# A change to a kernel

A Trainium2 kernel in raw Bass. Each change is traced through the code before it is run; then its result is given, and at the end why.

## The inputs

From the reference program:

~~~python
kernel_name = 'mk_flamingo_gated_d1_seqx_r8_5f47f2'
~~~

The reference program's inputs, by name, type and shape:

~~~text
x: float32 [16, 128, 256]
ctx_1024: float32 [16, 128, 128]
fside_BxSx2_0: float32 [16, 128, 2]
g_xattn: float32 [1]
g_ffn: float32 [1]
L0_xattn_Wq: float32 [256, 256]
L0_xattn_Wkv: float32 [128, 512]
L0_xattn_Wout: float32 [256, 256]
L0_xattn_bout: float32 [256]
L0_ffn_Wg: float32 [8, 256, 256]
L0_ffn_Wu: float32 [8, 256, 256]
L0_ffn_Wd: float32 [8, 256, 256]
L0_ffn_Ga: float32 [2, 256, 64]
L0_ffn_Gb: float32 [2, 64, 256]
L0_ffn_Ua: float32 [2, 256, 64]
L0_ffn_Ub: float32 [2, 64, 256]
L0_ffn_Da: float32 [2, 256, 64]
L0_ffn_Db: float32 [2, 64, 256]
L0_ffn_Wr: float32 [256, 8]
L0_ffn_temperature: float32 [1]
~~~

## The kernel

This version passes the check below. Parts that the changes do not touch are left out, as marked.

~~~python
import math
from contextlib import ExitStack
import concourse.bass as bass
from concourse import mybir
F32 = mybir.dt.float32
F32R = mybir.dt.float32r
F16 = mybir.dt.float16
I32 = mybir.dt.int32
ALU = mybir.AluOpType
ACT = mybir.ActivationFunctionType
AX_X = mybir.AxisListType.X
# ... lines 12 to 17 stand in the diff
    DK = D // P
    HEADS, HD = 32, 8
    QUAD = 4
    GROUPS = HEADS // QUAD
    ROWS = P // QUAD
    UNITS = 8
    UH = HEADS // UNITS
    AV = UNITS // 2
    NE, WCOLS = Wexp.shape[0], Wexp.shape[2]
    F = WCOLS // (3 * DK)
    FK = F // P
    NL, R = GaT.shape[0], GaT.shape[1]
    PARTS = [slice(0, 4), slice(4, 16)]
    SPLIT_STEPS = (0, 1, 2, B - 3, B - 2, B - 1)
    PW_ORDER = (1, 0, 2)
    TG = 4
    NG = B // TG
    GT = TG * P
    SCALE = 1.0 / math.sqrt(HD)
    EPS = 1e-5
    TWO_PI = 2.0 * math.pi
    PI2_HI = 6.28125
# ... lines 40 to 44 left out
    assert T == P and D == HEADS * HD and WCOLS == 6 * 256 and NL == 2 and B % 4 == 0
    ctx = ExitStack()
    with ctx:
        def sb(name, shape, dt=F32):
            return ctx.enter_context(nc.sbuf_tensor(name, shape, dt))
        def sem(name):
            return ctx.enter_context(nc.semaphore(name))
# ... lines 52 to 90 left out
        QR = sb("QR", [P, D])
        KA = sb("KA", [P, D])
        KB = sb("KB", [P, D])
        KR = sb("KR", [P, D])
        QS = sb("QS", [P, 2, HEADS, ROWS], F16)
        KS = sb("KS", [P, HEADS, ROWS], F16)
        KT = sb("KT", [P, GROUPS * P], F16)
        KP = sb("KP", [P, 2, QUAD, GROUPS, P], F16)
        QTA = sb("QTA", [P, GROUPS, P], F16)
        QTB = sb("QTB", [P, GROUPS, P], F16)
# ... lines 101 to 124 left out
        PS = ctx.enter_context(nc.psum_tensor("PS", [P, 8, 512], F32))
# ... lines 126 to 128 left out
        OUT_BANK = [6, 4]
        LORA_BANK = [2, 3, 0, 1, 5, 6]
        TBANK = PS[:, 4, :]
        TB16 = PS[:, 4, :].bitcast(F16)
        YBANK = PS[:, 5, :]
        OBANK = PS[:, 6, :]
        HBANK = PS[:, 7, :]
        d_x = [sem(f"d_x{i}") for i in range(4)]
        d_ws = [sem(f"d_ws{i}") for i in range(2)]
        d_ctx = [sem(f"d_ctx{i}") for i in range(2)]
        d_pw = [sem(f"d_pw{i}") for i in range(3)]
        d_gate, d_pos, d_lora, d_const, d_late = [
            sem(n) for n in ("d_gate", "d_pos", "d_lora", "d_const", "d_late")]
        zeroed, tanh_done, inv_temp, tgb_done = sem("zeroed"), sem("tanh_done"), sem("inv_temp"), sem("tgb_done")
        angles, trig, neg_sin = sem("angles"), sem("trig"), sem("neg_sin")
        stats1, guess1, rstd1 = sem("stats1"), sem("guess1"), sem("rstd1")
        pw_hi, pw_lo = sem("pw_hi"), sem("pw_lo")
        lora_ps, lora_added = sem("lora_ps"), sem("lora_added")
        wh_done, wl_done = sem("wh_done"), sem("wl_done")
        h_ready, hT_ps, hT_hi, hT_lo, q_ps = sem("h_ready"), sem("hT_ps"), sem("hT_hi"), sem("hT_lo"), sem("q_ps")
        xb_done = sem("xb_done")
        c_hi, c_lo, kv_ps, v_raw, v_done = sem("c_hi"), sem("c_lo"), sem("kv_ps"), sem("v_raw"), sem("v_done")
# ... lines 151 to 157 stand in the diff
        p2_ps, exp_done, av_ps = sem("p2_ps"), sem("exp_done"), sem("av_ps")
        o_sb = sem("o_sb")
        oT_ps, sums_inv, attn, aT_ps = sem("oT_ps"), sem("sums_inv"), sem("attn"), sem("aT_ps")
        a_hi, a_lo, proj_ps, x1_done = sem("a_hi"), sem("a_lo"), sem("proj_ps"), sem("x1_done")
        ln2 = sem("ln2")
        LN2, NEWTON = 8, 12
        newton2 = sem("newton2")
        h2_ready, h2T_ps, h2_hi, h2_lo = sem("h2_ready"), sem("h2T_ps"), sem("h2_hi"), sem("h2_lo")
        rt_ps, rt_sb, rtT_ps, rtT_sb = sem("rt_ps"), sem("rt_sb"), sem("rtT_ps"), sem("rtT_sb")
        r_pool, r_act, r_dve = sem("r_pool"), sem("r_act"), sem("r_dve")
        g_ps, u_ps, silu_done, m_done = sem("g_ps"), sem("u_ps"), sem("silu_done"), sem("m_done")
        CREDIT = 2 * TG
        mh_done, ml_done, d_ps, acc_done, d_out = sem("mh_done"), sem("ml_done"), sem("d_ps"), sem("acc_done"), sem("d_out")
        block = ctx.enter_context(nc.Block())
        def pipeline(eng, step):
            for i in (-2, -1, 0, 1, 2):
                step(i, i % 2)
            with eng.Fori(0, (B - 6) // 2) as half:
                i = eng.snap(2 * half + 3)
                step(i, 1)
                step(i + 1, 0)
            for i in range(B - 3, B):
                step(i, i % 2)
        def live(b):
            return not isinstance(b, int) or 0 <= b < B
        @block.sync
        def _(sp):
# ... lines 185 to 206 left out
            def spread_k(b, par):
                sp.wait_ge(kT_sb, b + 1)
                if has(b, 2):
                    sp.wait_ge(p2_ps, UNITS * (b - 1))
                if isinstance(b, int) and b < 2:
# ... lines 212 to 228 left out
        def _(pool):
            nc.gpsimd.memset(C15[:], 1.5)
            nc.gpsimd.memset(KS[:], 0.0).then_inc(zeroed, 1)
            nc.gpsimd.memset(QS[:], 0.0).then_inc(zeroed, 1)
            nc.gpsimd.memset(VA[:], 0.0).then_inc(zeroed, 1)
            pool.wait_ge(zeroed, 3)
            nc.gpsimd.memset(KS[:, :, 24], -1.0).then_inc(zeroed, 1)
# ... lines 236 to 245 left out
            def c_low(b):
                pool.wait_ge(c_hi, b + 1)
                if has(b, 1):
# ... lines 249 to 256 left out
            def rotate(b, terms, ta, tb, rot, hi, lo, done):
                pool.wait_ge(terms, 3 * (b + 1))
                if has(b, 1):
# ... lines 260 to 262 left out
            def low16(b, rot, S, at, hi, lo):
                pool.wait_ge(hi, b + 1)
                r = rot[:].rearrange("p (h d) -> p h d", d=HD)
                nc.gpsimd.tensor_tensor(S[:, :, at:at + HD], r, S[:, :, 0:HD], ALU.subtract).then_inc(lo, 1)
            def clear_max(b, par):
                if has(b, 2):
                    pool.wait_ge(qmT_ps, 2 * (b - 1))
                else:
                    pool.wait_ge(zeroed, 2)
                nc.gpsimd.tensor_tensor(QS[:, par, :, 24], KS[:, :, 25], KS[:, :, 25], ALU.add).then_inc(m_zero, 1)
            def newton(b):
                y, v, t = NW2[:, 2:3], NW2[:, 4:5], NW2[:, 3:4]
                pool.wait_ge(ln2, LN2 * (b + 1))
                if has(b, 1):
# ... lines 277 to 285 left out
            def v_place(b, par):
                pool.wait_ge(v_raw, b + 1)
                if has(b, 2):
                    pool.wait_ge(av_ps, AV * (b - 1))
                zero = KS[:, 0:16, 25:26].unsqueeze(2).to_broadcast([P, 16, 2, HD])
                nc.gpsimd.tensor_tensor(VA[:, par].rearrange("p n (s c) -> p n s c", s=2)[:, :, :, 0:HD],
                                        VRAW.rearrange("p (n s c) -> p n s c", s=2, c=HD), zero,
                                        ALU.add).then_inc(v_done, 1)
            def front(b, par):
                rotate(b, k_terms, KA, KB, KR, k_hi, k_lo, k_rot)
                clear_max(b, par)
                rotate(b, q_terms, QA, QB, QR, q_hi, q_lo, q_rot)
                low16(b, KR, KS, HD, k_hi, k_lo)
                low16(b, QR, QS[:, par], 2 * HD, q_hi, q_lo)
                if not isinstance(b, int) or b >= 2:
# ... lines 301 to 306 left out
                v, y, t = NW1[:, 0, s], RS1[:, s], NW1[:, 2, s]
                n = NEWTON * part
                pool.wait_ge(guess1, 3 * (part + 1))
                for k in range(3):
                    for o, a, c in ((t, y, y), (t, t, v), (t, t, None), (y, y, t)):
                        if n > NEWTON * part:
                            pool.wait_ge(rstd1, n)
                        if c is None:
                            nc.gpsimd.tensor_scalar(o, a, -0.5, 1.5, ALU.mult, ALU.add).then_inc(rstd1, 1)
                        else:
                            nc.gpsimd.tensor_tensor(o, a, c, ALU.mult).then_inc(rstd1, 1)
                        n += 1
            def low_third(e, n):
                c = slice(512 * n, 512 * (n + 1))
                pool.wait_ge(wh_done, 3 * e + n + 1)
                nc.gpsimd.tensor_tensor(WL[:, e, c], WS[:, e, c], WH[:, e, c].bitcast(F32),
                                        ALU.subtract).then_inc(wl_done, 1)
            def split_expert(e, slot):
                for n in range(3):
                    c = slice(512 * n, 512 * (n + 1))
                    nc.gpsimd.tensor_scalar(WH[:, slot, c], WS[:, slot, c], 1.0, None, ALU.mult).then_inc(wh_done, 1)
                    pool.wait_ge(wh_done, 3 * e + n + 1)
# ... lines 329 to 335 stand in the diff
                    project_low(1)
# ... lines 337 to 345 stand in the diff
                    nc.gpsimd.tensor_scalar(TGB[:], BOUT[:], TG2[:, 0:1], None, ALU.mult).then_inc(tgb_done, 1)
                    add_bias(0)
                    add_bias(1)
                if live(i - 1):
                    newton(i - 1)
                if isinstance(i, int) and i in SPLIT_STEPS[:-1]:
                    low_third(*divmod(SPLIT_STEPS.index(i), 3))
            def router(lo, hi, rp, ra, rd, between=None):
                cnt = [rp]
                s = slice(lo, hi)
                n = hi - lo
                def did(ins):
                    cnt[0] += 1
                    ins.then_inc(r_pool, 1)
                    pool.wait_ge(r_pool, cnt[0])
                th, sig, dist, zone, tmp, e1, e3, w = [RT[:, k, s, :] for k in range(8)]
                gt, eq = RC[:, 0, s], RC[:, 1, s]
                diff = gt
                wsum, none, some, fsum = [RV[:, k, s] for k in range(4)]
                def wide(v):
                    return v.unsqueeze(2).to_broadcast([P, n, NE])
                if rp == 0:
# ... lines 368 to 410 left out
        def _(act):
# ... lines 412 to 415 left out
            def project_high(n):
                if n == 3:
                    act.wait_ge(d_late, 48)
                    nc.scalar.activation(RWH[:], RW[:], ACT.Copy).then_inc(pw_hi, 1)
                else:
                    act.wait_ge(d_pw[PW_ORDER[n]], 16)
                    nc.scalar.activation(PWH[:, PW_ORDER[n], :], PW[:, PW_ORDER[n], :], ACT.Copy).then_inc(pw_hi, 1)
# ... lines 423 to 425 left out
            def c_high(b):
                if has(b, 1):
                    act.wait_ge(kv_ps, b)
                    act.wait_ge(c_lo, b)
                else:
                    act.wait_ge(d_ctx[0], 16)
                if isinstance(b, int) and b == CTX0 // P:
                    act.wait_ge(d_ctx[1], 16)
                nc.scalar.activation(CH[:], CTX[:, bass.ds(b * P, P)], ACT.Copy).then_inc(c_hi, 1)
            def hT_high(b):
                act.wait_ge(hT_ps, b + 1)
                if has(b, 1):
                    act.wait_ge(q_ps, b)
                    act.wait_ge(hT_lo, b)
                nc.scalar.activation(HTH[:], HBANK[:, 0:D], ACT.Copy).then_inc(hT_hi, 1)
            def v_evac(b):
                act.wait_ge(k_terms, 3 * (b + 1))
                if has(b, 1):
                    act.wait_ge(v_done, b)
                nc.scalar.activation(VRAW, TBANK[:, D:2 * D], ACT.Copy).then_inc(v_raw, 1)
            def k_evac(b):
                act.wait_ge(kT_ps, b + 1)
                if has(b, 1):
                    act.wait_ge(kp_dma, 16 * QUAD * b)
                nc.scalar.activation(KT[:], TB16, ACT.Copy).then_inc(kT_sb, 1)
            def q_evac(b):
# ... lines 452 to 458 stand in the diff
                    act.wait_ge(p2_ps, UNITS * (b - 1) + 4 * (half + 1))
                s = slice(GROUPS // 2 * half, GROUPS // 2 * (half + 1))
                nc.scalar.activation(QTB[:, s, :].rearrange("p g n -> p (g n)"), TB16[:, 512 * half:512 * (half + 1)],
                                     ACT.Copy).then_inc(qmT_sb, 1)
            def exps(b, u):
                act.wait_ge(p2_ps, UNITS * b + u + 1)
                if has(b, 1) or u >= 4:
                    act.wait_ge(av_ps, AV * b + u // 2 - 1)
                nc.scalar.activation(E[:, u % 4, :], LT[u % 2], ACT.Exp, scale=SCALE).then_inc(exp_done, 1)
            def o_evac(b):
                act.wait_ge(av_ps, AV * (b + 1))
                if has(b, 1):
                    act.wait_ge(oT_ps, b)
                nc.scalar.activation(OS[:], OBANK, ACT.Copy).then_inc(o_sb, 1)
            def a_high(b):
                act.wait_ge(aT_ps, b + 1)
                if has(b, 1):
                    act.wait_ge(proj_ps, b)
                    act.wait_ge(a_lo, b)
                nc.scalar.activation(ATH[:], YBANK[:, 0:D], ACT.Copy).then_inc(a_hi, 1)
            def h2_high(b):
                act.wait_ge(h2T_ps, b + 1)
                nc.scalar.activation(H2H[:, :, bass.ds(b * P, P)],
                                     YBANK[:, 0:D].rearrange("p (k n) -> p k n", k=DK), ACT.Copy).then_inc(h2_hi, 1)
# ... lines 483 to 489 stand in the diff
                if Bk:
                    exps(b, 0)
                    qm_evac(b, 1)
# ... lines 493 to 527 stand in the diff
                if isinstance(i, int) and i in SPLIT_STEPS:
                    k = SPLIT_STEPS.index(i)
                    act.wait_ge(lora_added, k + 1)
                    c = slice(512 * (k % 3), 512 * (k % 3 + 1))
                    nc.scalar.activation(WH[:, k // 3, c], WS[:, k // 3, c], ACT.Copy).then_inc(wh_done, 1)
            def router_tanh(lo, hi):
                s = slice(lo, hi)
                act.wait_ge(rtT_sb, hi // TG)
                act.wait_ge(inv_temp, 2)
                nc.scalar.activation(RT[:, 0, s, :], LG[:, s, :], ACT.Tanh, scale=HIT[:, 1:2]).then_inc(r_act, 1)
            def router_exps(lo, hi, rp, ra):
                s = slice(lo, hi)
                act.wait_ge(r_pool, rp + 5)
                nc.scalar.activation(RT[:, 2, s, :], RT[:, 1, s, :], ACT.Abs).then_inc(r_act, 1)
                act.wait_ge(r_act, ra + 2)
                nc.scalar.activation(RT[:, 5, s, :], RT[:, 2, s, :], ACT.Exp, scale=-1.0 / 0.1).then_inc(r_act, 1)
                nc.scalar.activation(RT[:, 6, s, :], RT[:, 2, s, :], ACT.Exp, scale=-1.0 / 0.3).then_inc(r_act, 1)
            pipeline(act, step)
            def silu(n, c):
                act.wait_ge(g_ps, FK * n + c + 1)
                if has(n, 1):
                    act.wait_ge(m_done, FK * (n - 1) + c + 1)
                nc.scalar.activation(SIL[:, c, :], PS[:, c, :], ACT.Silu).then_inc(silu_done, 1)
            def mid_high(n, c, par):
                act.wait_ge(m_done, FK * n + c + 1)
                if has(n, 2):
                    act.wait_ge(d_ps, n - 1)
                    act.wait_ge(ml_done, FK * (n - 2) + c + 1)
                nc.scalar.activation(MH[:, par, c, :], MID[:, c, :], ACT.Copy).then_inc(mh_done, 1)
# ... lines 557 to 583 left out
        def _(dve):
# ... lines 585 to 624 left out
            def norm1(b):
                dve.wait_ge(rstd1, NEWTON if isinstance(b, int) and b < PARTS[1].start else 2 * NEWTON)
                if has(b, 1):
# ... lines 628 to 630 left out
            def hT_low(b):
                dve.wait_ge(hT_hi, b + 1)
                if has(b, 1):
                    dve.wait_ge(q_ps, b)
                nc.vector.tensor_tensor(HTL[:], HBANK[:, 0:D], HTH[:].bitcast(F32), ALU.subtract).then_inc(hT_lo, 1)
            def rope(b, bank, ready, ta, tb, rot, terms):
                dve.wait_ge(ready, b + 1)
                if has(b, 1):
                    dve.wait_ge(rot, b)
                src = bank.rearrange("p (h a c) -> p h a c", h=HEADS, a=4)
                da = ta[:].rearrange("p (h a c) -> p h a c", h=HEADS, a=4)
                db = tb[:].rearrange("p (h a c) -> p h a c", h=HEADS, a=4)
                sin, cos, nsin = [TRIG[:, k, bass.ds(b, 1), :] for k in range(3)]
                nc.vector.tensor_tensor(da, src, cos.unsqueeze(3).to_broadcast([P, HEADS, 4, 2]),
                                        ALU.mult).then_inc(terms, 1)
                nc.vector.tensor_tensor(db[:, :, :, 0], src[:, :, :, 1], nsin.to_broadcast([P, HEADS, 4]),
                                        ALU.mult).then_inc(terms, 1)
                nc.vector.tensor_tensor(db[:, :, :, 1], src[:, :, :, 0], sin.to_broadcast([P, HEADS, 4]),
                                        ALU.mult).then_inc(terms, 1)
            def high16(b, rot, S, gap, done, hi, free, back, per):
                dve.wait_ge(done, b + 1)
                if has(b, back):
                    dve.wait_ge(free, per * (b - back + 1))
                else:
                    dve.wait_ge(zeroed, 4)
# ... lines 656 to 661 stand in the diff
                    dve.wait_ge(qT_ps, b + 1)
                nc.vector.tensor_reduce(QS[:, par, UH * u:UH * (u + 1), 24],
                                        LM[u % 2].rearrange("p (h n) -> p h n", h=UH),
                                        AX_X, ALU.max).then_inc(max_done, 1)
            def divide(b):
                dve.wait_ge(oT_ps, b + 1)
                o = YBANK.rearrange("p (n c) -> p n c", c=ROWS)
                if has(b, 1):
                    dve.wait_ge(attn, b)
                nc.vector.reciprocal(RSUM[:], o[:, :, 16:18]).then_inc(sums_inv, 1)
                dve.wait_ge(sums_inv, b + 1)
                if has(b, 1):
                    dve.wait_ge(aT_ps, b)
                nc.vector.tensor_tensor(AT[:].rearrange("p (n s c) -> p n s c", s=2, c=HD),
                                        o[:, :, 0:16].rearrange("p n (s c) -> p n s c", s=2),
                                        RSUM[:].unsqueeze(3).to_broadcast([P, HEADS // 2, 2, HD]),
                                        ALU.mult).then_inc(attn, 1)
            def a_low(b):
                dve.wait_ge(a_hi, b + 1)
                nc.vector.tensor_tensor(ATL[:], YBANK[:, 0:D], ATH[:].bitcast(F32), ALU.subtract).then_inc(a_lo, 1)
            def residual(b):
                dve.wait_ge(proj_ps, b + 1)
                dve.wait_ge(xb_done, b + 1)
                nc.vector.scalar_tensor_tensor(X[:, bass.ds(b, 1), :], YBANK[:, 0:D].unsqueeze(1), TG2[:, 0:1],
                                               X[:, bass.ds(b, 1), :], ALU.mult, ALU.add).then_inc(x1_done, 1)
# ... lines 687 to 699 stand in the diff
                nc.vector.tensor_scalar(NW2[:, 0:1], MV2[:, 1:2], EPS, None, ALU.add).then_inc(ln2, 1)
                dve.wait_ge(ln2, LN2 * b + 5)
# ... lines 702 to 707 stand in the diff
            def norm2(b):
                dve.wait_ge(newton2, NEWTON * (b + 1))
                if has(b, 1):
                    dve.wait_ge(h2T_ps, b)
                nc.vector.tensor_scalar(H2[:].unsqueeze(1), X[:, bass.ds(b, 1), :], MV2[:, 0:1], NW2[:, 2:3],
                                        ALU.subtract, ALU.mult).then_inc(h2_ready, 1)
            def h2_low(b):
                dve.wait_ge(h2_hi, b + 1)
                part = (slice(None), slice(None), bass.ds(b * P, P))
                nc.vector.tensor_tensor(H2L[part], YBANK[:, 0:D].rearrange("p (k n) -> p k n", k=DK),
                                        H2H[part].bitcast(F32), ALU.subtract).then_inc(h2_lo, 1)
            def add_lora(k):
                e, n = divmod(k, 3)
                if n == 0:
                    dve.wait_ge(d_ws[e], 16)
                dve.wait_ge(lora_ps, k + 1)
                w = WS[:, e, 512 * n:512 * (n + 1)]
                nc.vector.tensor_tensor(w, w, PS[:, LORA_BANK[k], :], ALU.add).then_inc(lora_added, 1)
            def logits_evac(g):
                dve.wait_ge(rt_ps, g + 1)
                if g:
                    dve.wait_ge(rtT_ps, g)
                else:
                    dve.wait_ge(kp_dma, 16 * QUAD * B)
                nc.vector.tensor_copy(RTS[:], RT_BANKS[g][0][0:NE, :]).then_inc(rt_sb, 1)
            def logits_place(g):
                dve.wait_ge(rtT_ps, g + 1)
                nc.vector.tensor_copy(LG[:, TG * g:TG * (g + 1), :].rearrange("p b e -> p (b e)"),
                                      RT_BANKS[g][1][:, 0:TG * NE]).then_inc(rtT_sb, 1)
# ... lines 737 to 761 stand in the diff
                    a_low(t)
# ... lines 763 to 787 stand in the diff
                if isinstance(i, int):
                    if i == -2:
                        stats1_part(1)
                        add_lora(0)
                        add_lora(1)
                    if i == -1:
                        for k in range(2, 6):
                            add_lora(k)
                        dve.wait_ge(d_gate, 48)
                        nc.vector.reciprocal(HIT[:, 0:1], TEMP[:]).then_inc(inv_temp, 1)
                        dve.wait_ge(inv_temp, 1)
                        nc.vector.tensor_scalar(HIT[:, 1:2], HIT[:, 0:1], 0.5, None, ALU.mult).then_inc(inv_temp, 1)
            def router_ranks(lo, hi, rp):
                s = slice(lo, hi)
                dve.wait_ge(r_pool, rp + 10)
                nc.vector.tensor_reduce(RT[:, 4, s, :], RC[:, 0, s], AX_X, ALU.add).then_inc(r_dve, 1)
            def router_sums(lo, hi, rp, rd):
                s = slice(lo, hi)
                e3, w, wsum, fsum, raw = RT[:, 6, s, :], RT[:, 7, s, :], RV[:, 0, s], RV[:, 3, s], RV[:, 4, s]
                dve.wait_ge(r_pool, rp + 13)
                nc.vector.tensor_reduce(wsum, w, AX_X, ALU.add).then_inc(r_dve, 1)
                nc.vector.tensor_reduce(raw, e3, AX_X, ALU.add).then_inc(r_dve, 1)
# ... lines 810 to 824 left out
            def mid_product(n, c):
                dve.wait_ge(silu_done, FK * n + c + 1)
                dve.wait_ge(u_ps, FK * n + c + 1)
                if has(n, 1):
# ... lines 829 to 831 left out
            def mid_low(n, c, par):
                dve.wait_ge(mh_done, FK * n + c + 1)
                if has(n, 2):
                    dve.wait_ge(d_ps, n - 1)
                nc.vector.tensor_tensor(ML[:, par, c, :], MID[:, c, :], MH[:, par, c, :].bitcast(F32),
                                        ALU.subtract).then_inc(ml_done, 1)
            def mid(n, par):
                for c in range(FK):
                    mid_product(n, c)
                for c in range(FK):
                    mid_low(n, c, par)
            def accumulate(n, e, g, par):
                dve.wait_ge(d_ps, n + 1)
                if has(n, NG):
                    dve.wait_ge(acc_done, CREDIT + TG * (n - NG + 1))
                else:
                    dve.wait_ge(r_pool, 42 if g == NG - 1 else 21)
                for k in range(TG):
                    tile = TG * g + k
                    o = PS[:, OUT_BANK[par]:OUT_BANK[par] + 2, :].rearrange("p a (c d) -> p (a c) d", c=2)[:, k, :]
                    nc.vector.scalar_tensor_tensor(X[:, tile, :], o, WT[:, tile, bass.ds(e, 1)], X[:, tile, :],
                                                   ALU.mult, ALU.add).then_inc(acc_done, 1)
            divide(B - 1)
            norm2(B - 2)
# ... lines 856 to 861 stand in the diff
            mid_low(0, 0, 0)
            norm2(B - 1)
            mid_low(0, 1, 0)
            h2_low(B - 1)
            mid_product(1, 0)
            mid_product(1, 1)
            logits_evac(NG - 1)
            logits_place(NG - 1)
            router_ranks(0, B - TG, 0)
            mid_low(1, 0, 1)
            mid_low(1, 1, 1)
            router_sums(0, B - TG, 0, 0)
            router_total(0, B - TG, 0, 0)
            accumulate(0, 0, 0, 0)
            mid(2, 0)
            accumulate(1, 0, 1, 1)
            mid(3, 1)
            accumulate(2, 0, 2, 0)
            router_ranks(B - TG, B, 21)
            mid(4, 0)
            router_sums(B - TG, B, 21, 8)
# ... lines 883 to 895 left out
        def _(pe):
# ... lines 897 to 902 left out
                    last = mm(PS[:, LORA_BANK[k], F * j:F * (j + 1)], LORA_A[:, n, e, P * j:P * (j + 1)],
                              LORA_B[:, n, e, :], start=True, stop=True)
                last.then_inc(lora_ps, 1)
            def product(dst, pairs):
                last = None
                ops = []
                for (sh, sl), (mh, ml) in pairs:
                    ops += [(sh, mh), (sh, ml), (sl, mh)]
                for n, (s, m) in enumerate(ops):
                    last = mm(dst, s, m, start=n == 0, stop=n == len(ops) - 1)
                return last
            def transpose_h(b):
                pe.wait_ge(h_ready, b + 1)
                if has(b, 1):
                    pe.wait_ge(q_terms, 3 * b)
                else:
                    pe.wait_ge(d_const, 16 * 2)
                for k in range(DK):
                    last = nc.tensor.transpose(HBANK[:, P * k:P * (k + 1)], H[:, P * k:P * (k + 1)], ID[:])
                last.then_inc(hT_ps, 1)
            def project_kv(b):
# ... lines 924 to 929 stand in the diff
            def project_q(b):
                pe.wait_ge(hT_lo, b + 1)
                if not has(b, 1):
                    pe.wait_ge(pw_lo, 2)
                product(HBANK[:, D:2 * D],
                        [((HTH[:, P * k:P * (k + 1)], HTL[:, P * k:P * (k + 1)]),
                          (PWH[:, 0, D * k:D * (k + 1)], PWL[:, 0, D * k:D * (k + 1)]))
                         for k in range(DK)]).then_inc(q_ps, 1)
            def transpose16(S, lo, hi, done):
                for g in range(lo, hi):
                    last = nc.tensor.transpose(TB16[:, P * g:P * (g + 1)],
                                               S[:, QUAD * g:QUAD * (g + 1), :].rearrange("p h r -> p (h r)"), ID16[:])
                last.then_inc(done, 1)
            def transpose_k(b):
                pe.wait_ge(k_lo, b + 1)
                pe.wait_ge(v_raw, b + 1)
                transpose16(KS, 0, GROUPS, kT_ps)
            def transpose_q(b, par):
                pe.wait_ge(q_lo, b + 1)
                pe.wait_ge(m_zero, b + 1)
                if has(b, 1):
                    pe.wait_ge(qmT_sb, 2 * b)
                else:
                    pe.wait_ge(kT_sb, 1)
                transpose16(QS[:, par], 0, GROUPS, qT_ps)
            def logits(b, u, par):
# ... lines 956 to 961 stand in the diff
                    pe.wait_ge(lora_added, 2)
                mm(LM[u % 2].rearrange("p (a n) -> p a n", a=QUAD), QTA[:, u, :], KP[:, par, :, u, :],
                   start=True, stop=True).then_inc(p1_ps, 1)
            def transpose_qm(b, half, par):
                pe.wait_ge(max_done, UNITS * b + 4 * (half + 1))
                if half:
                    pe.wait_ge(qmT_sb, 2 * b + 1)
                else:
                    if live(b + 1):
                        pe.wait_ge(kT_sb, b + 2)
                transpose16(QS[:, par], GROUPS // 2 * half, GROUPS // 2 * (half + 1), qmT_ps)
            def logits_t(b, u, par):
                if u % 4 == 0:
                    pe.wait_ge(qmT_sb, 2 * b + u // 4 + 1)
                if has(b, 1) or u >= 2:
                    pe.wait_ge(exp_done, UNITS * b + u - 1)
                elif u == 0:
                    pe.wait_ge(lora_added, 4)
                for j in range(QUAD):
                    last = mm(LT[u % 2][:, P * j:P * (j + 1)], KP[:, par, j, u, :], QTB[:, u, :],
                              start=True, stop=True)
                last.then_inc(p2_ps, 1)
            def attend(b, u, par):
                pe.wait_ge(exp_done, UNITS * b + 2 * (u + 1))
                if u == 0:
                    pe.wait_ge(v_done, b + 1)
                    if has(b, 1):
# ... lines 989 to 999 left out
            def transpose_o(b):
                pe.wait_ge(o_sb, b + 1)
                if has(b, 2):
# ... lines 1003 to 1011 left out
            def project_o(b):
                pe.wait_ge(a_lo, b + 1)
                if not has(b, 1):
# ... lines 1015 to 1019 left out
            def transpose_h2(b):
                pe.wait_ge(h2_ready, b + 1)
# ... lines 1022 to 1024 left out
                    last = nc.tensor.transpose(YBANK[:, P * k:P * (k + 1)], H2[:, P * k:P * (k + 1)], ID[:])
                last.then_inc(h2T_ps, 1)
            def router_logits(g):
                pe.wait_ge(h2_lo, TG * (g + 1))
                if g:
                    pe.wait_ge(rt_sb, g)
                else:
                    pe.wait_ge(max_done, UNITS * B)
                    pe.wait_ge(pw_lo, 4)
                s = slice(GT * g, GT * (g + 1))
                product(RT_BANKS[g][0][0:NE, :], [((RWH[:, k, :], RWL[:, k, :]), (H2H[:, k, s], H2L[:, k, s]))
                                                  for k in range(DK)]).then_inc(rt_ps, 1)
            def router_transpose(g):
                pe.wait_ge(rt_sb, g + 1)
                if g == NG - 1:
                    pe.wait_ge(qmT_sb, 2 * B)
                elif g:
                    pe.wait_ge(rtT_sb, g)
                for k in range(TG):
                    last = nc.tensor.transpose(RT_BANKS[g][1][:, NE * k:NE * (k + 1)], RTS[:, P * k:P * (k + 1)],
                                               ID[0:NE, 0:NE])
                last.then_inc(rtT_ps, 1)
# ... lines 1047 to 1053 stand in the diff
                def lm(u):
                    if Fr:
                        logits(f, u, 1 - par)
                def av(u):
                    if Bk:
                        attend(b, u, par)
                lt(0)
                if Bk:
                    transpose_qm(b, 1, par)
                lt(1)
                if Tl:
                    transpose_o(t)
                if Fr:
                    transpose_q(f, 1 - par)
                if A:
                    transpose_h(a)
# ... lines 1070 to 1122 stand in the diff
            pipeline(pe, step)
            def gate_up_columns(n, g, slot, c):
                for part, base, done in ((0, 0, g_ps), (1, 2, u_ps)):
                    if has(n, 1):
                        if part == 0:
                            pe.wait_ge(silu_done, FK * (n - 1) + c + 1)
                        else:
                            pe.wait_ge(m_done, FK * (n - 1) + c + 1)
                    cols = [slice(512 * part + F * k + P * c, 512 * part + F * k + P * (c + 1)) for k in range(DK)]
                    product(PS[:, base + c, :],
                            [((WH[:, slot, cols[k]], WL[:, slot, cols[k]]),
                              (H2H[:, k, GT * g:GT * (g + 1)], H2L[:, k, GT * g:GT * (g + 1)]))
                             for k in range(DK)]).then_inc(done, 1)
            def gate_up(n, g, slot):
                for c in range(FK):
                    gate_up_columns(n, g, slot, c)
            def down(n, slot, par):
                pe.wait_ge(ml_done, FK * (n + 1))
                pe.wait_ge(acc_done, TG * (n + 1))
                for k in range(TG):
                    bank = PS[:, OUT_BANK[par] + k // 2, D * (k % 2):D * (k % 2 + 1)]
                    t = slice(P * k, P * (k + 1))
# ... lines 1145 to 1150 left out
            def expert_group(e, s, g, final=False):
                n = NG * (e + s) + g
                nxt = NG * s + g + 1
                if not (final and nxt == 2 * NG):
# ... lines 1155 to 1158 left out
            def pair_of_experts(e, final=False):
                for s in range(2):
                    for g in range(NG):
                        expert_group(e, s, g, final)
            pe.sem_inc(acc_done, CREDIT)
            transpose_o(B - 1)
            pe.wait_ge(exp_done, UNITS * B)
# ... lines 1166 to 1188 left out
            pair_of_experts(NE - 2, final=True)
# ... lines 1190 to 1224 left out
~~~

## The check

Each version is built for the chip and then run in the instruction-level simulator with its race detector on. The run must end, and the outputs must be finite and agree with the reference within bounds. A version can fail by a data race, a semaphore race, a deadlock, NaN or inf, wrong values, a read of memory that it has not written, or a refusal by the build. The simulator fills memory that was never written with NaN and refuses most reads of bytes that still belong to an earlier tile.

## Change 1, to the kernel above

~~~diff
--- before.py
+++ after.py
@@ -12,6 +12,8 @@
 P = 128
 def has(b, back):
     return not isinstance(b, int) or b >= back
+def i_is(i, n):
+    return isinstance(i, int) and i == n
 def flamingo_kernel(nc, x, ctxT, pos, g_xattn, g_ffn, Wq, Wkv, Wout, bout, Wexp, GaT, Gb, UaT, Ub, DaT, Db,
                     Wr, temperature, ident, ident16, lower_tri, out):
     B, T, D = x.shape
@@ -151,7 +153,8 @@
         k_terms, q_terms = sem("k_terms"), sem("q_terms")
         k_rot, k_hi, k_lo = sem("k_rot"), sem("k_hi"), sem("k_lo")
         q_rot, q_hi, q_lo, m_zero = sem("q_rot"), sem("q_hi"), sem("q_lo"), sem("m_zero")
-        kT_ps, kT_sb, qT_ps, qT_sb = sem("kT_ps"), sem("kT_sb"), sem("qT_ps"), sem("qT_sb")
+        kT_ps, kT_sb, qT_ps = sem("kT_ps"), sem("kT_sb"), sem("qT_ps")
+        qT_sb, qT2_sb = sem("qT_sb"), sem("qT2_sb")
         kp_dma = sem("kp_dma")
         p1_ps, max_done = sem("p1_ps"), sem("max_done")
         qmT_ps, qmT_sb = sem("qmT_ps"), sem("qmT_sb")
@@ -329,7 +332,7 @@
                     nc.gpsimd.tensor_tensor(WL[:, slot, c], WS[:, slot, c], WH[:, slot, c].bitcast(F32),
                                             ALU.subtract).then_inc(wl_done, 1)
             def step(i, par):
-                if isinstance(i, int) and i == -2:
+                if i_is(i, -2):
                     newton1(0)
                     c_low(0)
                     project_low(0)
@@ -337,9 +340,9 @@
                     nc.gpsimd.memset(KP[:].rearrange("p a j g n -> p (a j g n)").bitcast(F32), 0.0).then_inc(zeroed, 1)
                 if live(i + 2):
                     front(i + 2, par)
-                if isinstance(i, int) and i == -2:
+                if i_is(i, -2):
                     project_low(2)
-                if isinstance(i, int) and i == -1:
+                if i_is(i, -1):
                     newton1(1)
                     project_low(3)
                     pool.wait_ge(tanh_done, 1)
@@ -452,7 +455,8 @@
                 act.wait_ge(qT_ps, b + 1)
                 if has(b, 1):
                     act.wait_ge(p1_ps, UNITS * b)
-                nc.scalar.activation(QTA[:].rearrange("p g n -> p (g n)"), TB16, ACT.Copy).then_inc(qT_sb, 1)
+                nc.scalar.activation(QTA[:, 0:GROUPS // 2, :].rearrange("p g n -> p (g n)"), TB16[:, 0:512],
+                                     ACT.Copy).then_inc(qT_sb, 1)
             def qm_evac(b, half):
                 act.wait_ge(qmT_ps, 2 * b + half + 1)
                 if has(b, 1):
@@ -483,7 +487,7 @@
             def step(i, par):
                 a, f, b, t, w = i + 2, i + 1, i, i - 1, i - 2
                 A, Fr, Bk, Tl, Wl = [live(n) for n in (a, f, b, t, w)]
-                if isinstance(i, int) and i == -2:
+                if i_is(i, -2):
                     c_high(0)
                     project_high(0)
                     project_high(1)
@@ -493,35 +497,34 @@
                     exps(b, 1)
                 if Fr:
                     q_evac(f)
-                if Bk:
-                    exps(b, 2)
                 if A:
                     hT_high(a)
                 if Bk:
+                    exps(b, 2)
                     exps(b, 3)
                 if A:
                     v_evac(a)
-                if Bk:
-                    exps(b, 4)
                 if Tl:
                     a_high(t)
                 if Bk:
+                    exps(b, 4)
                     exps(b, 5)
                     exps(b, 6)
-                    exps(b, 7)
                 if A:
                     k_evac(a)
+                if Bk:
+                    exps(b, 7)
+                if Fr:
+                    qm_evac(f, 0)
                 if Bk:
                     o_evac(b)
                 if Wl:
                     h2_high(w)
-                if Fr:
-                    qm_evac(f, 0)
                 if A and live(a + 1):
                     c_high(a + 1)
-                if isinstance(i, int) and i == -2:
+                if i_is(i, -2):
                     project_high(2)
-                if isinstance(i, int) and i == -1:
+                if i_is(i, -1):
                     act.wait_ge(d_gate, 48)
                     nc.scalar.activation(TG2[:], GATE[:], ACT.Tanh).then_inc(tanh_done, 1)
                     project_high(3)
@@ -656,6 +659,12 @@
                 src = rot[:].rearrange("p (h d) -> p h d", d=HD).unsqueeze(2).to_broadcast([P, HEADS, 2, HD])
                 dst = S[:, :, 0:2 * gap].rearrange("p h (r d) -> p h r d", r=2)[:, :, :, 0:HD]
                 nc.vector.tensor_copy(dst, src).then_inc(hi, 1)
+            def q_evac(b):
+                dve.wait_ge(qT_ps, b + 1)
+                if has(b, 1):
+                    dve.wait_ge(p1_ps, UNITS * b)
+                nc.vector.tensor_copy(QTA[:, GROUPS // 2:, :].rearrange("p g n -> p (g n)"),
+                                      TB16[:, 512:1024]).then_inc(qT2_sb, 1)
             def row_max(b, u, par):
                 dve.wait_ge(p1_ps, UNITS * b + u + 1)
                 if u == 0:
@@ -687,13 +696,16 @@
             def stats2(b):
                 dve.wait_ge(x1_done, b + 1)
                 if has(b, 1):
-                    dve.wait_ge(h2_ready, b)
                     dve.wait_ge(ln2, LN2 * b)
                 nc.vector.memset(TICK[:], 0.0).then_inc(ln2, 1)
                 nc.vector.bn_stats(ST2[:].unsqueeze(1), X[:, bass.ds(b, 1), :]).then_inc(ln2, 1)
+            def variance2(b):
                 dve.wait_ge(ln2, LN2 * b + 2)
+                if has(b, 1):
+                    dve.wait_ge(h2_ready, b)
                 nc.vector.memset(TICK[:], 0.0).then_inc(ln2, 1)
                 nc.vector.bn_aggr(MV2[:], ST2[:]).then_inc(ln2, 1)
+            def halves2(b):
                 dve.wait_ge(ln2, LN2 * b + 4)
                 if has(b, 1):
                     dve.wait_ge(newton2, NEWTON * b)
@@ -702,6 +714,7 @@
                 nc.vector.tensor_scalar(NW2[:, 1:2].bitcast(I32), NW2[:, 0:1].bitcast(I32), 1, None,
                                         ALU.arith_shift_right).then_inc(ln2, 1)
                 nc.vector.tensor_scalar(NW2[:, 4:5], NW2[:, 0:1], -0.5, None, ALU.mult).then_inc(ln2, 1)
+            def guess2(b):
                 dve.wait_ge(ln2, LN2 * b + 7)
                 nc.vector.tensor_scalar(NW2[:, 2:3].bitcast(I32), NW2[:, 1:2].bitcast(I32), -1.0,
                                         float(0x5f3759df), ALU.mult, ALU.add).then_inc(ln2, 1)
@@ -737,25 +750,30 @@
             def step(i, par):
                 a, f, b, t, w = i + 2, i + 1, i, i - 1, i - 2
                 A, Fr, Tl, Wl = [live(n) for n in (a, f, t, w)]
-                final = isinstance(i, int) and i == B - 1
+                final = i_is(i, B - 1)
                 def row(u):
                     if Fr:
                         row_max(f, u, 1 - par)
-                if isinstance(i, int) and i == -2:
+                if i_is(i, -2):
                     norm1(0)
                 if Tl:
                     divide(t)
                 if final:
                     logits_evac(0)
+                if Fr:
+                    q_evac(f)
+                row(0)
                 if A:
                     hT_low(a)
+                row(1)
+                if A:
                     rope(a, TBANK[:, 0:D], kv_ps, KA, KB, k_rot, k_terms)
-                row(0)
-                if A:
                     rope(a, HBANK[:, D:2 * D], q_ps, QA, QB, q_rot, q_terms)
                 if Wl:
                     norm2(w)
-                row(1)
+                if A:
+                    high16(a, KR, KS, 2 * HD, k_rot, k_hi, kT_ps, 1, 1)
+                row(2)
                 if final:
                     logits_place(0)
                 if Tl:
@@ -763,25 +781,28 @@
                 if final:
                     logits_evac(1)
                     logits_place(1)
+                row(3)
                 if A:
-                    high16(a, KR, KS, 2 * HD, k_rot, k_hi, kT_ps, 1, 1)
-                row(2)
-                row(3)
+                    high16(a, QR, QS[:, par], HD, q_rot, q_hi, qmT_ps, 2, 2)
                 if Tl:
                     residual(t)
-                if A:
-                    high16(a, QR, QS[:, par], HD, q_rot, q_hi, qmT_ps, 2, 2)
                 row(4)
                 if Tl:
                     stats2(t)
                 row(5)
+                if Tl:
+                    variance2(t)
                 if final:
                     logits_evac(2)
                 if Wl:
                     h2_low(w)
                 if final:
                     logits_place(2)
+                if Tl:
+                    halves2(t)
                 row(6)
+                if Tl:
+                    guess2(t)
                 row(7)
                 if A and live(a + 1):
                     norm1(a + 1)
@@ -856,6 +877,9 @@
             a_low(B - 1)
             residual(B - 1)
             stats2(B - 1)
+            variance2(B - 1)
+            halves2(B - 1)
+            guess2(B - 1)
             mid_product(0, 0)
             h2_low(B - 2)
             mid_product(0, 1)
@@ -924,6 +948,7 @@
                 pe.wait_ge(c_lo, b + 1)
                 if has(b, 1):
                     pe.wait_ge(qT_sb, b)
+                    pe.wait_ge(qT2_sb, b)
                 else:
                     pe.wait_ge(pw_lo, 1)
                 product(TBANK, [((CH[:], CL[:]), (PWH[:, 1, :], PWL[:, 1, :]))]).then_inc(kv_ps, 1)
@@ -956,6 +981,8 @@
                 if u == 0:
                     pe.wait_ge(kp_dma, 16 * QUAD * (b + 1))
                     pe.wait_ge(qT_sb, b + 1)
+                if u == UNITS // 2:
+                    pe.wait_ge(qT2_sb, b + 1)
                 if has(b, 1) or u >= 2:
                     pe.wait_ge(max_done, UNITS * b + u - 1)
                 elif u == 0:
@@ -1047,7 +1074,7 @@
             def step(i, par):
                 a, f, b, t, w = i + 2, i + 1, i, i - 1, i - 2
                 A, Fr, Bk, Tl, Wl = [live(n) for n in (a, f, b, t, w)]
-                final = isinstance(i, int) and i == B - 1
+                final = i_is(i, B - 1)
                 def lt(u):
                     if Bk:
                         logits_t(b, u, par)
@@ -1070,53 +1097,53 @@
                 if final:
                     router_logits(0)
                 lt(2)
+                lm(0)
+                lm(1)
                 if A:
                     project_kv(a)
                 lt(3)
                 av(0)
-                lm(0)
                 if A:
                     project_q(a)
-                if isinstance(i, int) and i == -2:
+                if i_is(i, -2):
                     low_rank(0)
                     low_rank(1)
                 if final:
                     router_transpose(0)
-                lt(4)
                 if Tl:
                     transpose_a(t)
+                lt(4)
                 if final:
                     router_logits(1)
-                lm(1)
+                lm(2)
                 lt(5)
                 av(1)
-                lm(2)
-                if isinstance(i, int) and i == -1:
+                lm(3)
+                if i_is(i, -1):
                     low_rank(2)
                     low_rank(3)
-                lt(6)
-                lm(3)
                 if final:
                     router_transpose(1)
                 if Tl:
                     project_o(t)
+                lt(6)
+                lm(4)
+                if A:
+                    transpose_k(a)
                 lt(7)
                 av(2)
-                lm(4)
                 if final:
                     router_logits(2)
+                lm(5)
+                if Fr:
+                    transpose_qm(f, 0, 1 - par)
                 av(3)
-                if isinstance(i, int) and i == -1:
+                if i_is(i, -1):
                     low_rank(4)
                     low_rank(5)
-                lm(5)
-                if A:
-                    transpose_k(a)
                 if Wl:
                     transpose_h2(w)
                 lm(6)
-                if Fr:
-                    transpose_qm(f, 0, 1 - par)
                 lm(7)
                 if final:
                     router_transpose(2)
~~~

### Trace

1. Inventory, in diff order.
- `i_is(i, n)` is a helper equal to the old `isinstance(i, int) and i == n`.
- A new semaphore `qT2_sb` is added.
- The Pool, ACT, DVE and PE `step` conditions are respelled.
- ACT `q_evac` copies only `TB16[:, 0:512]` into `QTA[:, 0:4]`.
- ACT order changes: exps(2), exps(4), exps(7) and `qm_evac(f, 0)` move.
- A new DVE `q_evac` copies `TB16[:, 512:1024]` into `QTA[:, 4:]` and increments `qT2_sb`.
- `stats2` is split into `stats2`, `variance2`, `halves2` and `guess2`, and its `h2_ready` wait moves.
- The DVE rows, ropes and `high16` calls are reordered, and the tail calls the four pieces.
- `project_kv` and `logits` at u=4 wait on `qT2_sb`.
- PE order changes: the lm calls come earlier, and lt(4), lt(6), `transpose_k` and `transpose_qm` move.

2. `i_is` with a snapped loop value returns False, and with an int compares it, as before. Nothing changes in behaviour.

3. Split of QTA. With GROUPS=8, ACT writes groups 0..3 and DVE writes 4..7. 1024 fp16 columns are 2048 bytes, the whole of bank 4, so both sources are in range, and reading fp16 from PSUM is legal. `logits(b, u)` reads `QTA[:, u, :]`. Units 0..3 are covered by `qT_sb >= b+1` and units 4..7 by `qT2_sb >= b+1`. The WAR on QTA is covered on both engines by `p1_ps >= 8*b`.

4. Does a later PE write to bank 4 overrun the DVE read? `project_kv(a)` waits `qT2_sb >= a`, and a=f+1, so it includes the copy of f. At i=B-2, a=B is dead and `project_kv` is skipped. The next writer is `transpose_qm(f, 0)`, but lm(4) stands before it on PE and has waited `qT2_sb >= f+1`. That path is ordered.

5. Statistics. Per tile, `ln2` reaches 2 after `stats2`, 4 after `variance2`, 7 after `halves2` and 8 after `guess2`, which matches LN2=8 and the waits 2, 4, 5 and 7. MV2 is overwritten only after `h2_ready >= t`. `norm2(w)`, w=t-1, gives exactly t and stands earlier in the DVE step. ST2 is protected by `ln2 >= 8*b`. NW2 is rewritten after `newton2 >= 12*b`. The tail calls all four parts, so `norm2(B-1)` gets its last Newton result.

6. Middle trip for deadlock: b=5, f=6, a=7, t=4, w=3.
- PE lm(0), lm(1) need `max_done` 47 and 48, both from tile 5. DVE passes `q_evac(6)` and row(0), then `hT_low(7)`, whose `hT_hi` ACT gives after its `q_evac`.
- `project_kv(7)` lets rope K run, then `v_evac(7)`. `project_q(7)` has `hT_lo`.
- `transpose_a(4)` precedes lt(4), so ACT `a_high(4)` before exps(4) is fed.
- lm(2) needs 49 (row 0) and lm(3) needs 50 (row 1). Row(2) then frees `a_low(4)` and `project_o(4)`.
- lt(6) needs `exp_done` 45, which exps(4) gives. lm(4) needs 51 (row 2).
- `transpose_k(7)` needs `k_lo`, behind both Pool rotates. Their ropes are already done, and `clear_max(7)` needs `qmT_ps` 12, given by `transpose_qm(5, 1)`.
- lt(7) needs 46. `k_evac(7)` precedes exps(7), and `transpose_k` precedes both on PE.
- `transpose_qm(6, 0)` needs `max_done` 52 (row 3) and `kT_sb` 8 (`k_evac(7)`). av(3) needs 48 from exps(7), after `k_evac`.
- lm(6) needs 53 (row 4), which is behind `residual(4)`, fed by `project_o(4)`.
- lm(7) needs 54 (row 5). `h2_low(3)` needs `h2_high(3)`, after `o_evac(5)` and av(3).
No cycle appears.

7. First trips. At i=-2 only a=0 is live: `transpose_h`, `project_kv`, `project_q`, `low_rank(0)`, `low_rank(1)`, `transpose_k`. At i=-1, lm(0) waits `lora_added >= 2`, given at the end of DVE step -2. `low_rank(2)` and `low_rank(3)` use banks 0 and 1, and lt(0) at i=0 waits `lora_added >= 4`. These close.

8. Last trip, i=B-1. The order `router_logits(0)`, evac 0, `router_transpose(0)`, place 0, `transpose_a`, `router_logits(1)`, `a_low`, evac 1, `router_transpose(1)`, `project_o` is consistent. The `RT_BANKS` definition is left out.

9. Can the two readers of bank 4 overlap? ACT waits `qT_ps >= b+1` and `p1_ps >= 8*b`. DVE waits the same two. Neither waits for the other's `qT_sb` or `qT2_sb`. After `transpose_q(f)` increments `qT_ps`, within the step ACT has only exps(b, 1) ahead of its copy and DVE has only `divide(t)`. At i=-1, b=-1 and t=-2 are dead, so both engines can already sit at the wait and start on the same increment. Each reads 512 columns of bank 4 on all 128 partitions.

10. Do disjoint columns save it? The Trainium skill's PSUM page states that any two of TensorE, ScalarE and VectorE on one bank × quadrant at once raise `PSUM_COLLISION`, ScalarE read with VectorE read included, also at disjoint columns, and that the readers mostly get wrong data. Both halves lie in bank 4 and cover the same quadrants, so they collide.

11. Do the other shared banks show an order? `v_evac` waits `k_terms >= 3*(b+1)` so it follows the rope's reads of TBANK. `hT_low` waits `hT_hi`, `a_low` waits `a_hi`, and `h2_low` waits `h2_hi`. Each printed ACT/DVE pair on one bank is chained. The new pair has no chain.

12. Weighing. Deadlock, counts, QTA coverage and later PE writes close. The open fault is the unordered ACT and DVE reads of bank 4, first possible at i=-1 and recurring for each tile. It should be reported as a PSUM bank conflict. The remaining doubt is whether the detector treats two reads as one. The forecast is a data race.

Verdict before the run: it fails with a data race (chance of passing: 24 in 100).

### Result

The version failed with a data race.

~~~text
PsumBankConflict: PSUM bank conflict (core 0): DVE READ(PS) and the earlier Activation READ(PS) both use PSUM bank 4, partitions 0-31, and nothing orders them: the earlier instruction is Activation instruction #14 and engine DVE is only synchronized with Activation instructions through #11.
Prior Instruction I-921 : ACT Activation wait:S[qT_ps]>=1 out=[dt.float16@QTA_set:[[1024, 128], [1, 512]]] in=[dt.float16@PS_set+4096:[[8192, 128], [1, 512]], 0, 1, 0] func=ActivationFunctionType.Copy  update:S[qT_sb]++1
Current Instruction I-1718 : DVE TensorCopy wait:S[qT_ps]>=1 out=[dt.float16@QTA_set+512:[[1024, 128], [1, 512]]] in=[dt.float16@PS_set+4608:[[8192, 128], [1, 512]]]  update:S[qT2_sb]++1
~~~

## Trying a fix

Steps 9 to 11 already found this fault. Activation instruction #14 is `I-921`, the `qT_sb` copy; DVE's `I-1718` updates `qT2_sb`. Both wait only for `qT_ps` >= 1 before reading bank 4, while DVE knows Activation only through #11. DVE needs a wait on `qT_sb`.

~~~diff
--- before.py
+++ after.py
@@ -662,4 +662,5 @@
             def q_evac(b):
                 dve.wait_ge(qT_ps, b + 1)
+                dve.wait_ge(qT_sb, b + 1)
                 if has(b, 1):
                     dve.wait_ge(p1_ps, UNITS * b)
~~~

The DVE read now follows the ACT read of the same tile. ACT's next reads of bank 4 come behind `k_terms`, or behind PE writes that waited for `qT2_sb`. The new risk is a deadlock, but ACT's copy needs only exps(b, 0), exps(b, 1) and `qm_evac(b, 1)`, whose inputs come from the previous step or from PE work before `transpose_q`. A second conflict at left-out lines remains possible, so a pass is likely but not certain. Chance of passing: 87 in 100.

The patched version passed the check.

The run confirms that the wait on `qT_sb` closes the conflict without a deadlock or another detected fault; the patched version was not run on a chip. It cures the fault and keeps both copies on their engines. It gives up the overlap of the two reads, and DVE's `qT_ps` wait becomes redundant in `q_evac`. The opposite order, Activation waiting on `qT2_sb`, is another place to mend, untested here.

## Why change 1 failed

The deciding rule is in the message: two engines on one bank and partition group must be ordered, reads and disjoint columns included. The Trainium skill's PSUM page states the same hazard per bank and 32-partition quadrant.

Before the change Activation alone made this copy, so the tile had one reader there. On a chip, overlapping reads would raise an error status and mostly return wrong data, by that page.

The trace in hindsight. The forecast was right, and the i=-1 trip that step 9 picked is the one in the message. Steps 9 and 10 decided it. Step 12's doubt whether two reads count is settled: the message reports READ against READ. Step 11's sweep of the other shared banks covers printed pairs; the definitions of `LM` and `LT` and part of `transpose_h2` are left out. The deadlock count of step 6 gets support from the patched version, which keeps the new order of the queues and passed.

To carry over. When a PSUM evacuation is split between ScalarE and VectorE, check whether both halves lie in one bank and touch the same 32-partition quadrant. If they do, a semaphore must order the two reads, although they touch disjoint columns and write nothing there.
